# A change to a kernel

A Trainium2 kernel in Tile for eight cores. Each change is traced through the code before it is run; then its result is given, and at the end why.

## The inputs

From the reference program:

~~~python
kernel_name = 'mk_seq_postln_d1_jaxref_r8_fe7d10'
~~~

The reference program's inputs, by name, type and shape, before any split over the cores:

~~~text
L0_attn_x: bfloat16 [2, 1024, 128]
L0_attn_W_in: bfloat16 [128, 512]
L0_attn_conv_w: bfloat16 [256, 1, 4]
L0_attn_conv_b: bfloat16 [256]
L0_attn_W_x: bfloat16 [256, 32]
L0_attn_W_dt: bfloat16 [256, 256]
L0_attn_b_dt: bfloat16 [256]
L0_attn_A_log: bfloat16 [16]
L0_attn_D: bfloat16 [256]
L0_attn_W_out: bfloat16 [256, 128]
L0_ffn_w_g: bfloat16 [128, 8]
L0_ffn_c_fc: bfloat16 [8, 128, 512]
L0_ffn_c_proj: bfloat16 [8, 512, 128]
~~~

## The kernel

This version passes the check below. Lines that stand in the diff are not repeated here, as marked.

~~~python
import concourse.bass as bass
import concourse.tile as tile
from concourse import mybir
A = mybir.AluOpType
F = mybir.ActivationFunctionType
ET = mybir.EngineType
AX = mybir.AxisListType
bf = mybir.dt.bfloat16
f32 = mybir.dt.float32
u32 = mybir.dt.uint32
G8 = [list(range(8))]
NQ = 2
T = 1024 // NQ
H = T // 2
# ... lines 15 to 21 stand in the diff
        "L0_attn_W_dt": (None, ("core_b", "hbm")),
        "L0_attn_b_dt": (("core_b", "hbm"),),
    }
def kernel(tc, ins, outs):
    nc = tc.nc
    v, s, pl, pe, sp = nc.vector, nc.scalar, nc.gpsimd, nc.tensor, nc.sync
    x, W_in, conv_w, conv_b = (ins["L0_attn_" + k] for k in ("x", "W_in", "conv_w", "conv_b"))
    W_x, W_dt, b_dt, A_log = (ins["L0_attn_" + k] for k in ("W_x", "W_dt", "b_dt", "A_log"))
    Dp, W_out = ins["L0_attn_D"], ins["L0_attn_W_out"]
    w_g, c_fc, c_proj = ins["L0_ffn_w_g"], ins["L0_ffn_c_fc"], ins["L0_ffn_c_proj"]
    out = outs[0]
    with (
        tc.sbuf_pool(name="c", bufs=1) as c,
        tc.sbuf_pool(name="w", bufs=2) as w,
# ... lines 36 to 53 stand in the diff
        sp.dma_start(out=Wd[:], in_=W_dt[:].rearrange("(m p) n -> p m n", p=128))
        Wx = c.tile([128, 2, 32], bf, name="Wx")
        sp.dma_start(out=Wx[:], in_=W_x[:].rearrange("(m p) n -> p m n", p=128))
        bd = c.tile([128, 1], bf, name="bd")
        for h in range(2):
            sp.dma_start(out=bd[64 * h:64 * h + 64, :], in_=b_dt[:].unsqueeze(1))
        Al = c.tile([16, 1], bf, name="Al")
# ... lines 61 to 79 stand in the diff
        pl.affine_select(E[:], ones[:, 0:384], [[-1, 384]], A.is_equal, 0.0, base=128, channel_multiplier=1)
        ident = E[:, 128:256]
        rep = c.tile([128, 2, 8, 8, 16], bf, name="rep")
        R16 = c.tile([16, 8, 16], bf, name="R16")
# ... lines 84 to 94 stand in the diff
        selD = c.tile([128, 2, 64], bf, name="selD")
        wz = c.tile([128, 64], bf, name="wz")
        Ap = c.tile([128, 1], f32, name="Ap")
        Apos = c.tile([128, 1], f32, name="Apos")
        xT = c.tile([128, 3 + 1024], bf, name="xT")
        xc = [c.tile([128, 2, T], bf, name=f"xc{q}") for q in range(NQ)]
        zs = [c.tile([128, H], bf, name=f"zs{q}") for q in range(NQ)]
        Br = [c.tile([128, T], bf, name=f"Br{q}") for q in range(NQ)]
# ... lines 103 to 123 stand in the diff
                for k in range(4):
# ... lines 125 to 183 stand in the diff
                yps[q] = P("y", [128, H], name="y")
                for m in range(2):
                    for h in range(2):
                        pe.matmul(yps[q][64 * h:64 * h + 64, :], selD[:, m, :], xc[q][:, m, h * H:(h + 1) * H], start=m == 0, stop=False)
# ... lines 188 to 199 stand in the diff
        def ln_stats(src):
            st = w.tile([128, 6], f32, tag="st", name="st")
# ... lines 202 to 333 stand in the diff
                               ident[r, 64 * h:64 * h + 64].unsqueeze(2).to_broadcast([64, 64, 16]))
                pl.memset(rep[r, 1 - h], 0.0)
            pl.affine_select(bs0[:], ones[:].rearrange("p (j k) -> p j k", j=8), [[128, 8], [-16, 64]], A.is_ge, 0.0,
# ... lines 337 to 421 stand in the diff
~~~

## The check

Each version is built for the chip and then run in the instruction-level simulator with its race detector on. The run must end, and the outputs must be finite and agree with the reference within bounds. A version can fail by a data race, a semaphore race, a deadlock, NaN or inf, wrong values, a read of memory that it has not written, or a refusal by the build. The simulator fills memory that was never written with NaN and refuses most reads of bytes that still belong to an earlier tile. Tile gives a tile its slot at its first write; tiles of one tag take their slots in the order in which the code first writes them, while other ready work may be reordered; a deadlock over slots is found when the kernel is built. The race detector takes semaphore waits and drains, with what follows from them, as order. Queue order serves between TensorE's matmuls and transposes, except in the row-tile case below; on another engine it does not order a compute instruction's write after an earlier compute instruction's read, whatever the distance. It also counts as data races, when nothing orders them, two engines on one PSUM bank and 32-partition quadrant, reads included; two matmuls from different row tiles of one tiling mode into one bank and quadrant; and two Pool instructions in which different Q7 cores both read or both write the same 16 partitions, the cores being counted from each operand's start partition. A wait on an engine's compute instruction covers its earlier compute instructions. Most reads of SBUF or PSUM bytes last written under another tensor's name are refused, padding included.

## Change 1, to the kernel above

~~~diff
--- before.py
+++ after.py
@@ -15,7 +15,8 @@
 CAP = 640.0
 EXP30 = 1.0686474581524463e13
 LN_EPS = 1e-5
-POOL_B = {0: (2, 5), 1: (1, 4)}
+POOL_B = {0: (4, 7), 1: (3, 5)}
+NB = 8 * 2 * NQ
 def input_shard_spec():
     return {
         "L0_attn_x": ("core_a", None, None),
@@ -36,18 +37,19 @@
         tc.psum_pool(name="ps", bufs=1) as ps_,
     ):
         def P(tag, shape, dt_=f32, name=None):
-            return ps_.tile(shape, dt_, tag=tag, name=name or tag, bufs={"r": 4, "m": 1, "y": 1, "e": 2}[tag])
-        s.preload_act_table_set("silu_and_others")
+            return ps_.tile(shape, dt_, tag=tag, name=name or tag, bufs={"r": 3, "m": 1, "y": 1, "e": 2, "f": 1}[tag])
         wu = c.tile([128, 256], bf, name="wu")
         v.memset(wu[:], 0.0)
-        xt = c.tile([128, 8, 128], bf, name="xt")
-        xr = x[:].rearrange("b (j p) d -> p (b j) d", p=128)
-        for q in range(2):
-            sp.dma_start(out=xt[:, 4 * q:4 * q + 4, :], in_=xr[:, 4 * q:4 * q + 4, :])
-        cwr = c.tile([1, 1024], bf, name="cwr")
-        s.dma_start(out=cwr[:], in_=conv_w[:].rearrange("c o k -> o (c k)"))
+        xt = [c.tile([128, 4, 128], bf, name=f"xt{q}") for q in range(NQ)]
+        cwb = c.tile([128, 2, 128, 4], bf, name="cwb")
         Wi = c.tile([128, 512], bf, name="Wi")
-        s.dma_start(out=Wi[:], in_=W_in[:, :])
+        sp.dma_start(out=xt[0][:], in_=x[0, 0:T, :].rearrange("(p j) d -> p j d", j=4))
+        cwf = conv_w[:].rearrange("c o k -> o (c k)")
+        for m in range(2):
+            s.dma_start(out=cwb[:, m].rearrange("p c k -> p (c k)"), in_=cwf[:, 512 * m:512 * m + 512].to_broadcast([128, 512]))
+        sp.dma_start(out=Wi[:], in_=W_in[:, :])
+        sp.dma_start(out=xt[1][:], in_=x[0, T:2 * T, :].rearrange("(p j) d -> p j d", j=4))
+        s.preload_act_table_set("silu_and_others")
         cb = c.tile([128, 2], bf, name="cb")
         s.dma_start(out=cb[:], in_=conv_b[:].rearrange("(m p) -> p m", p=128))
         Wd = c.tile([128, 2, 64], bf, name="Wd")
@@ -61,19 +63,27 @@
         sp.dma_start(out=Al[:], in_=A_log[:].unsqueeze(1))
         Dt = c.tile([128, 2], bf, name="Dt")
         sp.dma_start(out=Dt[:], in_=Dp[:].rearrange("(m p) -> p m", p=128))
-        Wo = c.tile([64, 4, 128], bf, name="Wo")
-        sp.dma_start(out=Wo[:], in_=W_out[:].rearrange("(g p) d -> p g d", p=64))
-        wg = c.tile([128, 8], bf, name="wg")
-        sp.dma_start(out=wg[:], in_=w_g[:, :])
         Wf = c.tile([128, 8, 512], bf, name="Wf")
         sp.dma_start(out=Wf[:], in_=c_fc[:].rearrange("e p h -> p e h"))
+        Wo = c.tile([128, 4, 128], bf, name="Wo")
+        wg = c.tile([128, 8], bf, name="wg")
         Wp = c.tile([128, 8, 4, 128], bf, name="Wp")
-        sp.dma_start(out=Wp[:].rearrange("p e k d -> p (e k) d"), in_=c_proj[:].rearrange("e (k p) d -> p (e k) d", p=128))
+        xow = [c.tile([128, 128], bf, name=f"xow{q}") for q in range(NQ)]
+        def late_loads():
+            sp.dma_start(out=Wp[:], in_=c_proj[:].rearrange("e (p k) d -> p e k d", k=4))
+            for h in range(2):
+                sp.dma_start(out=Wo[64 * h:64 * h + 64], in_=W_out[:].rearrange("(g p) d -> p g d", p=64))
+            sp.dma_start(out=wg[:], in_=w_g[:, :])
+            pid_s = sp.partition_id()
+            g64 = sp.snap((pid_s % 4) * 64)
+            for q in range(NQ):
+                for h in range(2):
+                    sp.dma_start(out=xow[q][64 * h:64 * h + 64, :], in_=x[0, bass.ds(g64 + (T * q + H * h), 64), :])
         pid_v = v.partition_id()
         pid_p = pl.partition_id()
         g_v = v.snap(pid_v % 4)
         b4_v = v.snap((pid_v // 4) * 4)
-        b4_p = pl.snap((pid_p // 4) * 4)
+        beta = pl.snap((pid_p // 4) * (8 * NQ) + pid_p % 4)
         ones = c.tile([128, 512], bf, name="ones")
         pl.memset(ones[:], 1.0)
         E = c.tile([128, 384], bf, name="E")
@@ -84,11 +94,10 @@
         bs = c.tile([128, 8, 64], bf, name="bs")
         bs0 = c.tile([128, 8, 64], bf, name="bs0")
         tri = c.tile([128, 128], bf, name="tri")
-        io8 = c.tile([128, 8], f32, name="io8")
-        V = c.tile([128, 16], bf, name="V")
-        mk = c.tile([128, NQ, 8, NQ], bf, name="mk")
-        nhalf = c.tile([128, 1], f32, name="nhalf")
-        ygz = [c.tile([64, 8, 128], bf, name=f"yg{q}") for q in range(NQ)]
+        io8 = c.tile([128, 8], u32, name="io8")
+        PB = [c.tile([128, NB], bf, name=f"PB{q}") for q in range(NQ)]
+        mkT = [c.tile([NB, 128], bf, name=f"mkT{q}") for q in range(NQ)]
+        ygz = [c.tile([128, 8, 64], bf, name=f"yg{q}") for q in range(NQ)]
         Wk = c.tile([128, 4, 256], bf, name="Wk")
         WBC = c.tile([128, 2, 2, 8, 16], bf, name="WBC")
         sel = c.tile([128, 2, 64], bf, name="sel")
@@ -103,21 +112,24 @@
         Cr = [c.tile([128, T], bf, name=f"Cr{q}") for q in range(NQ)]
         dt = [c.tile([128, H], bf, name=f"dt{q}") for q in range(NQ)]
         du = [c.tile([128, H], bf, name=f"du{q}") for q in range(NQ)]
+        us = [c.tile([128, 8, 2, H], bf, name=f"us{q}") for q in range(NQ)]
         def warm(n, N=256):
             d = P("e", [128, 512], name="warm")
             for _ in range(n):
                 pe.matmul(d[:, 0:N], wu[:, 0:128], wu[:, 0:N], start=True, stop=True)
-        def conv_weights():
-            for m in range(2):
-                cp = P("e", [128, 128, 4], name="cwp")
-                pe.matmul(cp[:].rearrange("p c k -> p (c k)"), ones[0:1, 0:128], cwr[:, 512 * m:512 * m + 512], start=True, stop=True)
-                v.tensor_tensor(Wk[:, :, 128 * m:128 * m + 128].rearrange("p k c -> p c k"), cp[:],
-                                Wi[:, 128 * m:128 * m + 128].unsqueeze(2).to_broadcast([128, 128, 4]), A.mult)
+        def conv_weights(m):
+            v.tensor_tensor(Wk[:, :, 128 * m:128 * m + 128].rearrange("p k c -> p c k"), cwb[:, m],
+                            Wi[:, 128 * m:128 * m + 128].unsqueeze(2).to_broadcast([128, 128, 4]), A.mult)
         def transpose_x(q):
-            tp = P("r", [128, T], bf, name="tp")
+            tp = P("f" if q == 0 else "y", [128, T], bf, name="tp")
             for j in range(4):
-                pe.transpose(tp[:, 128 * j:128 * j + 128], xt[:, q * 4 + j, :], ident)
-            v.tensor_copy(xT[:, 3 + q * T:3 + (q + 1) * T], tp[:])
+                pe.transpose(tp[:, 128 * j:128 * j + 128], xt[q][:, j, :], ident)
+            dst = xT[:, 3 + q * T:3 + (q + 1) * T].rearrange("d (p j) -> d j p", j=4)
+            src = tp[:].rearrange("d (j p) -> d j p", j=4)
+            if q == 0:
+                s.activation(dst, src, F.Copy)
+            else:
+                v.tensor_copy(dst, src)
         def conv(q):
             for m in range(2):
                 ps = P("r", [128, T], name="xcp")
@@ -125,59 +137,67 @@
                     pe.matmul(ps[:], Wk[:, k, 128 * m:128 * m + 128], xT[:, q * T + k:q * T + k + T], start=k == 0, stop=k == 3)
                 s.activation(xc[q][:, m, :], ps[:], F.Silu, bias=cb[:, m:m + 1])
         def zgate(q):
-            ps = P("m", [128, H], name="zp")
+            ps = P("f", [128, H], name="zp")
             for h in range(2):
                 pe.matmul(ps[64 * h:64 * h + 64, :], wz[:], xT[:, 3 + q * T + h * H:3 + q * T + (h + 1) * H], start=True, stop=True)
             s.activation(zs[q][:], ps[:], F.Silu)
-        def delta(q):
-            ps = P("e", [128, H], name="dtp")
-            for m in range(2):
+        dtp, up, ex, eL = {}, {}, {}, {}
+        def delta_mm(q):
+            dtp[q] = P("e", [128, H], name="dtp")
+            up[q] = P("e", [128, H], name="up")
+            for w_, d in ((Wd, dtp[q]), (sel, up[q])):
+                for m in range(2):
+                    for h in range(2):
+                        pe.matmul(d[64 * h:64 * h + 64, :], w_[:, m, :], xc[q][:, m, h * H:(h + 1) * H], start=m == 0, stop=m == 1)
+            ex[q] = w.tile([128, H], f32, tag="ex", name="ex")
+            s.activation(ex[q][:], dtp[q][:], F.Exp, bias=bd[:])
+        def delta_ln(q):
+            e2 = w.tile([128, H], f32, tag="e2", name="e2")
+            v.tensor_scalar(e2[:], ex[q][:], EXP30, None, A.min)
+            eL[q] = w.tile([128, H], f32, tag="L", name="L")
+            s.activation(eL[q][:], e2[:], F.Ln, bias=1.0)
+        def delta_dt(q):
+            v.scalar_tensor_tensor(dt[q][:], dtp[q][:], bd[:], eL[q][:], A.add, A.max)
+            v.tensor_tensor(du[q][:], up[q][:], dt[q][:], A.mult)
+        def u_dma(q, js):
+            for j in js:
                 for h in range(2):
-                    pe.matmul(ps[64 * h:64 * h + 64, :], Wd[:, m, :], xc[q][:, m, h * H:(h + 1) * H], start=m == 0, stop=m == 1)
-            pu = P("e", [128, H], name="up")
-            for m in range(2):
-                for h in range(2):
-                    pe.matmul(pu[64 * h:64 * h + 64, :], sel[:, m, :], xc[q][:, m, h * H:(h + 1) * H], start=m == 0, stop=m == 1)
-            e = w.tile([128, H], f32, tag="ex", name="ex")
-            s.activation(e[:], ps[:], F.Exp, bias=bd[:])
-            e2 = w.tile([128, H], f32, tag="e2", name="e2")
-            v.tensor_scalar(e2[:], e[:], EXP30, None, A.min)
-            L = w.tile([128, H], f32, tag="L", name="L")
-            s.activation(L[:], e2[:], F.Ln, bias=1.0)
-            v.scalar_tensor_tensor(dt[q][:], ps[:], bd[:], L[:], A.add, A.max)
-            v.tensor_tensor(du[q][:], pu[:], dt[q][:], A.mult)
+                    k = 64 * h + 8 * j
+                    sp.dma_start(out=us[q][:, j, h, :], in_=du[q][k:k + 8, :].unsqueeze(1).to_broadcast([8, 16, H]))
         def bc(q, a):
             dst = (Br, Cr)[a][q]
             ps = P("m", [128, T], name="bcp")
             for m in range(2):
                 pe.matmul(ps[:], WBC[:, m, a].rearrange("p c n -> p (c n)"), xc[q][:, m, :], start=m == 0, stop=m == 1)
             s.activation(dst[:], ps[:], F.Copy)
-        at, ut, bt, ht, hct = {}, {}, {}, {}, {}
+        at, bt, ht, hct = {}, {}, {}, {}
         yps = {}
-        def emit_rep(q, j):
-            for dst, src in ((at, dt[q]), (ut, du[q])):
-                ps = P("r", [128, T], name="rp")
-                for h in range(2):
-                    pe.matmul(ps[:, h * H:(h + 1) * H], rep[:, h, j].rearrange("k c n -> k (c n)"), src[:], start=True, stop=True)
-                if dst is at:
-                    t = w.tile([128, T], f32, tag="a", name="a", bufs=8)
-                    s.activation(t[:], ps[:], F.Exp, scale=Ap[:])
-                else:
-                    t = w.tile([128, T], bf, tag="us", name="us", bufs=8)
-                    s.activation(t[:], ps[:], F.Copy)
-                dst[q, j] = t
-        def emit_b(q, j):
-            t = w.tile([128, T], bf, tag="b", name="b", bufs=6)
-            (pl if j in POOL_B[q] else v).tensor_tensor(t[:], ut[q, j][:], Br[q][:], A.mult)
+        def rep_mm(src, j):
+            ps = P("r", [128, T], name="rp")
+            for h in range(2):
+                pe.matmul(ps[:, h * H:(h + 1) * H], rep[:, h, j].rearrange("k c n -> k (c n)"), src[:], start=True, stop=True)
+            return ps
+        def rep_a(q, j):
+            ps = rep_mm(dt[q], j)
+            at[q, j] = w.tile([128, T], f32, tag="a", name="a", bufs=12)
+            s.activation(at[q, j][:], ps[:], F.Exp, scale=Ap[:])
+        def rep_u(q, j):
+            ps = rep_mm(du[q], j)
+            s.activation(us[q][:, j].rearrange("p h t -> p (h t)"), ps[:], F.Copy)
+        def emit_b(q, j, src=None):
+            t = w.tile([128, T], bf, tag="b", name="b", bufs=8)
+            if src is None:
+                src = us[q][:, j].rearrange("p h t -> p (h t)")
+            (pl if j in POOL_B[q] else v).tensor_tensor(t[:], src, Br[q][:], A.mult)
             bt[q, j] = t
         def emit_scan(q, j):
             t = w.tile([128, T], bf, tag="h", name="hh", bufs=10)
             init = 0.0 if q == 0 else ht[q - 1, j][:, T - 1:T]
             v.tensor_tensor_scan(t[:], at[q, j][:], bt[q, j][:], init, A.mult, A.add)
             ht[q, j] = t
-        def emit_hc(q, j, eng):
-            t = w.tile([128, T], bf, tag="hc", name="hc", bufs=6)
-            eng.tensor_tensor(t[:], ht[q, j][:], Cr[q][:], A.mult)
+        def emit_hc(q, j, eng=None):
+            t = w.tile([128, T], bf, tag="hc", name="hc", bufs=8)
+            (eng or pl).tensor_tensor(t[:], ht[q, j][:], Cr[q][:], A.mult)
             hct[q, j] = t
         def emit_y(q, j):
             if j == 0:
@@ -188,12 +208,11 @@
             for h in range(2):
                 pe.matmul(yps[q][64 * h:64 * h + 64, :], bs[:, j, :], hct[q, j][:, h * H:(h + 1) * H], start=False, stop=j == 7)
         ya = {}
+        def gate_y(q):
+            v.tensor_tensor(ygz[q][:, bass.ds(b4_v, 4), :], yps[q][:].rearrange("p (s t) -> p s t", s=4),
+                            zs[q][:].rearrange("p (s t) -> p s t", s=4), A.mult)
         def exchange_y(q):
-            for h in range(2):
-                r = slice(64 * h, 64 * h + 64)
-                v.tensor_tensor(ygz[q][:, bass.ds(b4_v + 2 * h, 2), :], yps[q][r, :].rearrange("p (s t) -> p s t", s=2),
-                                zs[q][r, :].rearrange("p (s t) -> p s t", s=2), A.mult)
-            ya[q] = c.tile([64, 8, 128], bf, name=f"ya{q}")
+            ya[q] = c.tile([128, 8, 64], bf, name=f"ya{q}")
             with tc.collective(replica_groups=G8, shared_outs=[ya[q][:]], sems=1) as cc:
                 n = cc.remote_dma_broadcast_einops(ya[q][:], ygz[q][:], remote_sem=cc.sems[0], rearrange="R p S f -> S p R f")
                 cc.wait_inc(cc.sems[0], n, acquire=[ya[q][:]])
@@ -202,132 +221,135 @@
             v.bn_stats(st[:], src)
             mv = w.tile([128, 2], f32, tag="mv", name="mv")
             v.bn_aggr(mv[:], st[:])
-            ve = w.tile([128, 1], f32, tag="ve", name="ve")
-            v.tensor_scalar(ve[:], mv[:, 1:2], LN_EPS, None, A.add)
             rs = w.tile([128, 1], f32, tag="rs", name="rs")
-            pl.tensor_tensor(rs[:], ve[:], nhalf[:], A.pow)
+            pl.tensor_scalar(rs[:], mv[:, 1:2], LN_EPS, -0.5, A.add, A.pow)
             return mv, rs
-        cnt = c.tile([128, NQ, 16], bf, name="cnt")
+        cnt = c.tile([NB, 16], bf, name="cnt")
         xb = [c.tile([128, 128], bf, name=f"xb{q}") for q in range(NQ)]
-        xl = [c.tile([128, 128], bf, name=f"xl{q}") for q in range(NQ)]
-        oh = [c.tile([128, 16], bf, name=f"oh{q}") for q in range(NQ)]
+        oh = [c.tile([128, 2, 8], bf, name=f"oh{q}") for q in range(NQ)]
+        ohp = [c.tile([128, 2, 8], f32, name=f"ohp{q}") for q in range(NQ)]
         pw = [c.tile([128, 2], f32, name=f"pw{q}") for q in range(NQ)]
-        pre = [c.tile([128, 16], f32, name=f"pre{q}") for q in range(NQ)]
         xT1 = [c.tile([128, 128], bf, name=f"xT1_{q}") for q in range(NQ)]
-        xow = [c.tile([128, 128], bf, name=f"xow{q}") for q in range(NQ)]
-        def tokens(q):
+        tk = {}
+        def tokens_a(q):
             po = P("m", [128, 128], name="po")
             for r in range(8):
-                pe.matmul(po[:], ya[q][:, r, :], Wo[:, r % 4, :], start=r == 0, stop=r == 7)
+                for h in range(2):
+                    hs = slice(64 * h, 64 * h + 64)
+                    pe.matmul(po[hs, :], ya[q][hs, r, :], Wo[hs, r % 4, :], start=r == 0, stop=r == 7)
             sx = w.tile([128, 128], f32, tag="sx", name="sx")
             v.tensor_tensor(sx[:], po[:], xow[q][:], A.add)
-            mv, rs = ln_stats(sx[:])
+            tk[q] = (sx,) + ln_stats(sx[:])
+        def tokens_b(q):
+            sx, mv, rs = tk[q]
             v.tensor_scalar(xb[q][:], sx[:], mv[:, 0:1], rs[:], A.subtract, A.mult)
             tp = P("m", [128, 128], bf, name="tp1")
             pe.transpose(tp[:], xb[q][:], ident)
-            v.tensor_copy(xT1[q][:], tp[:])
-            x1 = w.tile([128, 128], f32, tag="x1", name="x1")
-            v.tensor_scalar(x1[:], sx[:], mv[:, 0:1], rs[:], A.subtract, A.mult)
-            pl.tensor_tensor(xl[q][:], x1[:], xb[q][:], A.subtract)
-        def gate(q):
+            tk[q] = tp
+        def tokens_c(q):
+            v.tensor_copy(xT1[q][:], tk[q][:])
+        def gate_a(q):
             lp = P("m", [128, 8], name="lp")
             pe.matmul(lp[:], xT1[q][:], wg[:], start=True, stop=True)
             tv = w.tile([128, 8], f32, tag="tv", name="tv")
             ti = w.tile([128, 8], u32, tag="ti", name="ti")
             v.max(tv[:], lp[:])
             v.max_index(ti[:], tv[:], lp[:])
-            tf = w.tile([128, 2], f32, tag="tf", name="tf")
-            v.tensor_copy(tf[:], ti[:, 0:2])
             d = w.tile([128, 1], f32, tag="d", name="d")
             v.tensor_tensor(d[:], tv[:, 0:1], tv[:, 1:2], A.subtract)
+            v.tensor_tensor(oh[q][:], io8[:].unsqueeze(1).to_broadcast([128, 2, 8]),
+                            ti[:, 0:2].unsqueeze(2).to_broadcast([128, 2, 8]), A.is_equal)
+            tk[q] = d
+        def gate_t(q):
+            t = w.tile([128, 1], f32, tag="t", name="t")
+            s.activation(t[:], tk[q][:], F.Tanh, scale=0.5)
+            tk[q] = t
+        def gate_b(q):
             for k in range(2):
-                v.tensor_scalar(oh[q][:, 8 * k:8 * k + 8], io8[:], tf[:, k:k + 1], None, A.is_equal)
-            t = w.tile([128, 1], f32, tag="t", name="t")
-            s.activation(t[:], d[:], F.Tanh, scale=0.5)
-            cp = P("m", [128, 32], name="cp")
-            pe.matmul(cp[:, 0:16], ones[:, 0:128], oh[q][:], start=True, stop=True)
-            pe.matmul(cp[:, 16:32], tri[:], oh[q][:], start=True, stop=True)
-            v.tensor_copy(cnt[:, q], cp[:, 0:16])
-            v.tensor_copy(pre[q][:], cp[:, 16:32])
-            v.tensor_scalar(pw[q][:, 0:1], t[:], 0.5, 0.5, A.mult, A.add)
-            v.tensor_scalar(pw[q][:, 1:2], t[:], -0.5, 0.5, A.mult, A.add)
-        def ffn(q, es):
+                v.tensor_scalar(pw[q][:, k:k + 1], tk[q][:], 0.5 - k, 0.5, A.mult, A.add)
+            v.tensor_tensor(ohp[q][:], oh[q][:], pw[q][:].unsqueeze(2).to_broadcast([128, 2, 8]), A.mult)
+        def ffn(q, tags, after):
             ggs = {}
             eo = {}
             def fc(e):
                 ps = P("r", [128, 4, 128], name="fp")
                 for k in range(4):
-                    pe.matmul(ps[:, k, :], Wf[:, e, 128 * k:128 * k + 128], xT1[q][:], start=True, stop=True)
+                    pe.matmul(ps[:, k, :], Wf[:, e].rearrange("d (p k) -> d k p", k=4)[:, k, :], xT1[q][:], start=True, stop=True)
                 ggs[e] = w.tile([128, 4, 128], bf, tag="gg", name="gg", bufs=4)
                 s.activation(ggs[e][:], ps[:], F.Gelu)
             def proj(e):
                 if e % 4 == 0:
-                    eo[e // 4] = P("e", [128, 4, 128], name="eo")
+                    eo[e // 4] = P(tags[e // 4], [128, 4, 128], name="eo")
                 for k in range(4):
                     pe.matmul(eo[e // 4][:, e % 4, :], ggs[e][:, k, :], Wp[:, e, k, :], start=k == 0, stop=k == 3)
             for e in range(8):
                 fc(e)
                 if e >= 2:
                     proj(e - 2)
-                if es is not None and e == 5:
-                    s.activation(es[:, 0:4, :], eo[0][:], F.Copy)
+                if after is not None:
+                    after(e, eo)
             proj(6)
             proj(7)
-            if es is not None:
-                s.activation(es[:, 4:8, :], eo[1][:], F.Copy)
             return eo
-        ca = c.tile([128, 8, NQ, 16], bf, name="ca")
-        tot = c.tile([128, 8], f32, name="tot")
+        ca = c.tile([NB, 8, 16], bf, name="ca")
         def exchange_counts():
+            cp = P("m", [NB, 16], name="cp")
+            for q in range(NQ):
+                pe.matmul(cp[:], PB[q][:], oh[q][:].rearrange("p k e -> p (k e)"), start=q == 0, stop=q == NQ - 1)
+            v.tensor_copy(cnt[:], cp[:])
             with tc.collective(replica_groups=G8, shared_outs=[ca[:]], sems=1) as cc:
-                n = cc.remote_dma_broadcast_einops(ca[:].rearrange("p r q e -> p r (q e)"),
-                                                   cnt[:].rearrange("p q e -> p (q e)"),
-                                                   remote_sem=cc.sems[0], repeat="R p f -> S p R f")
+                n = cc.remote_dma_broadcast_einops(ca[:], cnt[:], remote_sem=cc.sems[0], repeat="R p f -> S p R f")
                 cc.wait_inc(cc.sems[0], n, acquire=[ca[:]])
-            v.tensor_reduce(tot[:], ca[:].rearrange("p r q (k e) -> p k e (r q)", k=2)[:, 0], AX.X, A.add)
-        def weights(q):
-            pr = w.tile([128, 8 * NQ, 16], bf, tag="pr", name="pr")
-            v.tensor_tensor(pr[:], ca[:].rearrange("p r q e -> p (r q) e"),
-                            mk[:, q].rearrange("p r q -> p (r q)").unsqueeze(2).to_broadcast([128, 8 * NQ, 16]), A.mult)
-            base = w.tile([128, 16], f32, tag="base", name="base")
-            v.tensor_reduce(base[:], pr[:].rearrange("p r e -> p e r"), AX.X, A.add)
-            v.tensor_tensor(base[:, 8:16], base[:, 8:16], tot[:], A.add)
-            v.tensor_tensor(base[:], base[:], pre[q][:], A.add)
-            kp = w.tile([128, 16], f32, tag="kp", name="kp")
-            v.scalar_tensor_tensor(kp[:], base[:], CAP, oh[q][:], A.is_lt, A.mult)
-            w0 = w.tile([128, 8], f32, tag="w0", name="w0")
-            v.tensor_scalar(w0[:], kp[:, 0:8], pw[q][:, 0:1], None, A.mult)
-            wq = w.tile([128, 8], f32, tag="wq", name="wq")
-            v.scalar_tensor_tensor(wq[:], kp[:, 8:16], pw[q][:, 1:2], w0[:], A.mult, A.add)
-            return wq
-        def combine(q, src, wq, eng):
-            mu = w.tile([128, 8, 128], bf, tag="mu", name="mu")
-            for hf in range(2):
-                eng.tensor_tensor(mu[:, 4 * hf:4 * hf + 4, :], src(hf),
-                                  wq[:, 4 * hf:4 * hf + 4].unsqueeze(2).to_broadcast([128, 4, 128]), A.mult)
-            so = P("r", [128, 128], name="so")
-            pe.matmul(so[:], ident, xb[q][:], start=True, stop=False)
-            pe.matmul(so[:], ident, xl[q][:], start=False, stop=False)
-            for e in range(8):
-                pe.matmul(so[:], ident, mu[:, e, :], start=False, stop=e == 7)
-            return so
-        def finish(q, so):
-            mv, rs = ln_stats(so[:])
+        def weights():
+            base = P("m", [128, NQ, 16], name="base")
+            res = []
+            for q in range(NQ):
+                pe.matmul(base[:, q, :], tri[:], oh[q][:].rearrange("p k e -> p (k e)"), start=True, stop=False)
+                for r in range(8):
+                    pe.matmul(base[:, q, :], mkT[q][:], ca[:, r, :], start=False, stop=False)
+                for r in range(8):
+                    pe.matmul(base[:, q, 8:16], ones[0:NB, 0:128], ca[:, r, 0:8], start=False, stop=r == 7)
+            for q in range(NQ):
+                kp = w.tile([128, 2, 8], f32, tag="kp", name="kp")
+                v.scalar_tensor_tensor(kp[:].rearrange("p k e -> p (k e)"), base[:, q, :], CAP, ohp[q][:].rearrange("p k e -> p (k e)"), A.is_lt, A.mult)
+                res.append(kp)
+            out_ = []
+            for q in range(NQ):
+                wq = w.tile([128, 8], f32, tag="wq", name="wq")
+                v.tensor_tensor(wq[:], res[q][:, 0, :], res[q][:, 1, :], A.add)
+                out_.append(wq)
+            return out_
+        so, mu = {}, {}
+        def combine_start(q, tag):
+            mu[q] = c.tile([128, 8, 128], bf, name=f"mu{q}")
+            so[q] = P(tag, [128, 128], name="so")
+            pe.matmul(so[q][:], ident, xb[q][:], start=True, stop=False)
+        def combine(q, eo, wq, e0, e1):
+            v.tensor_tensor(mu[q][:, e0:e1, :], eo[e0 // 4][:, e0 % 4:(e1 - 1) % 4 + 1, :],
+                            wq[:, e0:e1].unsqueeze(2).to_broadcast([128, e1 - e0, 128]), A.mult)
+            for e in range(e0, e1):
+                pe.matmul(so[q][:], ident, mu[q][:, e, :], start=False, stop=e == 7)
+        def finish(q, mv, rs):
             ob = c.tile([128, 128], bf, name=f"ob{q}")
-            v.tensor_scalar(ob[:], so[:], mv[:, 0:1], rs[:], A.subtract, A.mult)
+            v.tensor_scalar(ob[:], so[q][:], mv[:, 0:1], rs[:], A.subtract, A.mult)
             oa = c.tile([128, 8, 128], bf, name=f"oa{q}")
             with tc.collective(replica_groups=G8, shared_outs=[oa[:]], sems=1) as cc:
                 n = cc.remote_dma_broadcast_einops(oa[:], ob[:], remote_sem=cc.sems[0], repeat="R p f -> S p R f")
                 cc.wait_inc(cc.sems[0], n, acquire=[oa[:]])
-            for b in range(2):
-                (sp if b == 0 else s).dma_start(
-                    out=out[b, q * T:(q + 1) * T, :].rearrange("(g p) d -> p g d", p=128), in_=oa[:, 4 * b:4 * b + 4, :])
+            for h in range(2):
+                for b in range(2):
+                    t0 = q * T + h * H
+                    (sp if b == 0 else s).dma_start(out=out[b, t0:t0 + H, :].rearrange("(g i) d -> i g d", i=64),
+                                                    in_=oa[64 * h:64 * h + 64, 4 * b:4 * b + 4, :])
         with tc.manual_schedule(engines={ET.Activation, ET.PE, ET.DVE, ET.Pool}):
-            warm(14)
             v.memset(xT[:, 0:3], 0.0)
-            conv_weights()
-            for q in range(2):
-                transpose_x(q)
+            warm(9)
+            transpose_x(0)
+            warm(3)
+            for m in range(2):
+                conv_weights(m)
+            conv(0)
+            transpose_x(1)
             for h in range(2):
                 r = slice(64 * h, 64 * h + 64)
                 pl.tensor_copy(rep[r, h].rearrange("k j c n -> k (j c) n"),
@@ -337,85 +359,139 @@
                              base=0, channel_multiplier=1)
             pl.affine_select(bs[:], bs0[:], [[-128, 8], [16, 64]], A.is_ge, 0.0, base=15, channel_multiplier=-1)
             pl.affine_select(tri[:], ones[:, 0:128], [[1, 128]], A.is_gt, 0.0, base=0, channel_multiplier=-1)
-            pl.iota(io8[:], [[1, 8]], base=0, channel_multiplier=0, allow_small_or_imprecise_dtypes=True)
-            pl.memset(V[:, 0:8], 1.0)
-            pl.memset(V[:, 8:16], 0.0)
-            for q in range(NQ):
-                for q2 in range(NQ):
-                    off = 8 - pid_p if q2 == q else (4 - b4_p if q2 < q else 8 - b4_p)
-                    pl.tensor_copy(mk[:, q, :, q2], V[:, bass.ds(off, 8)])
-            pl.memset(nhalf[:], -0.5)
+            pl.memset(tri[0:64, 64:128], 0.0)
+            pl.iota(io8[:], [[1, 8]], base=0, channel_multiplier=0)
+            for q in range(NQ):
+                pl.memset(PB[q][:], 0.0)
+                for h in range(2):
+                    off = beta + (8 * q + 4 * h)
+                    pl.memset(PB[q][64 * h:64 * h + 64, bass.ds(off, 1)], 1.0)
+                    pl.tensor_copy(mkT[q][:, 64 * h:64 * h + 64], tri[0:NB, bass.ds(off, 1)].to_broadcast([NB, 64]))
             for q in range(NQ):
                 pl.memset(ygz[q][:], 0.0)
             for m in range(2):
                 v.tensor_copy(WBC[:, m], Wx[:, m, :].rearrange("p (a n) -> p a n", a=2).unsqueeze(2).to_broadcast([128, 2, 8, 16]))
             for m in range(2):
                 v.tensor_copy(sel[:, m, :], E[:, bass.ds(g_v * 64 + (128 - 128 * m), 64)])
+            v.tensor_copy(R16[:], ident[0:16, 0:16].unsqueeze(1).to_broadcast([16, 8, 16]))
             v.tensor_copy(wz[:], Wi[:, bass.ds(g_v * 64 + 256, 64)])
-            v.tensor_copy(R16[:], ident[0:16, 0:16].unsqueeze(1).to_broadcast([16, 8, 16]))
             for m in range(2):
                 v.tensor_scalar(selD[:, m, :], sel[:, m, :], Dt[:, m:m + 1], None, A.mult)
-            conv(0)
-            conv(1)
-            for q in range(NQ):
-                zgate(q)
             s.preload_act_table_set("natural_log_exp_and_others")
             Aps = P("m", [128, 512], name="Aps")
             pe.matmul(Aps[:, 0:1], R16[:].rearrange("k c n -> k (c n)"), Al[:], start=True, stop=True)
+            delta_mm(0)
             s.activation(Apos[:], Aps[:, 0:1], F.Exp)
             v.tensor_scalar(Ap[:], Apos[:], -1.0, None, A.mult)
-            delta(0)
-            emit_rep(0, 0)
             bc(0, 0)
-            emit_b(0, 0)
-            emit_rep(0, 1)
+            delta_ln(0)
+            delta_dt(0)
+            u_dma(0, range(2, 8))
+            late_loads()
+            rep_a(0, 0)
+            emit_b(0, 0, rep_mm(du[0], 0)[:])
+            rep_u(0, 1)
+            rep_a(0, 1)
+            bc(0, 1)
             emit_scan(0, 0)
-            bc(0, 1)
-            emit_b(0, 1)
-            emit_hc(0, 0, pl)
-            emit_rep(0, 2)
-            delta(1)
-            emit_b(0, 2)
-            steps = [(q, j) for q in range(NQ) for j in range(8)]
-            done_b = 3
-            done_rep = 3
-            for i, (q, j) in enumerate(steps):
-                if i > 0:
-                    emit_scan(q, j)
-                while done_rep < min(i + 5, 16):
-                    emit_rep(*steps[done_rep])
-                    done_rep += 1
-                if i in (3, 4):
-                    bc(1, i - 3)
-                while done_b < min(i + 4, 16):
-                    emit_b(*steps[done_b])
-                    done_b += 1
-                if i > 0:
-                    emit_hc(q, j, v if i == 15 else pl)
-                if i == 9:
-                    exchange_y(0)
-                    for qq in range(NQ):
-                        v.tensor_copy(xow[qq][:], xt[:, bass.ds(g_v + 4 * qq, 1), :].rearrange("p o d -> p (o d)"))
-                if i == 11:
-                    tokens(0)
-                if i == 12:
-                    s.preload_act_table_set("gelu_and_others")
-                    gate(0)
-                    es = c.tile([128, 8, 128], bf, name="es")
-                    ffn(0, es)
-                if i < 12 and i >= 1:
-                    emit_y(*steps[i - 1])
-                if i >= 13:
-                    for ii in ([11, 12] if i == 13 else [i - 1]):
-                        emit_y(*steps[ii])
-            emit_y(1, 7)
+            emit_hc(0, 0)
+            for j in range(2, 8):
+                rep_a(0, j)
+            s.preload_act_table_set("silu_and_others")
+            conv(1)
+            for q in range(NQ):
+                zgate(q)
+            s.preload_act_table_set("natural_log_exp_and_others")
+            for j in range(1, 7):
+                emit_b(0, j)
+                emit_scan(0, j)
+                emit_hc(0, j)
+                if j <= 4:
+                    emit_y(0, j - 1)
+                if j == 4:
+                    delta_mm(1)
+                    bc(1, 0)
+            emit_b(0, 7)
+            delta_ln(1)
+            emit_scan(0, 7)
+            emit_hc(0, 7)
+            delta_dt(1)
+            u_dma(1, range(2, 8))
+            rep_a(1, 0)
+            emit_b(1, 0, rep_mm(du[1], 0)[:])
+            rep_u(1, 1)
+            rep_a(1, 1)
+            bc(1, 1)
+            emit_y(0, 4)
+            emit_y(0, 5)
+            rep_a(1, 2)
+            emit_scan(1, 0)
+            emit_b(1, 1)
+            emit_hc(1, 0)
+            emit_y(0, 6)
+            emit_y(0, 7)
+            rep_a(1, 3)
+            emit_scan(1, 1)
+            for j in range(4, 8):
+                rep_a(1, j)
+            s.preload_act_table_set("gelu_and_others")
+            gate_y(0)
+            emit_b(1, 2)
+            emit_b(1, 3)
+            exchange_y(0)
+            emit_hc(1, 1)
+            emit_scan(1, 2)
+            emit_hc(1, 2)
+            tokens_a(0)
+            emit_b(1, 4)
+            emit_scan(1, 3)
+            emit_hc(1, 3)
+            tokens_b(0)
+            emit_scan(1, 4)
+            emit_hc(1, 4)
+            tokens_c(0)
+            emit_b(1, 5)
+            gate_a(0)
+            gate_t(0)
+            for j in range(4):
+                emit_y(1, j)
+            eo0 = ffn(0, "ee", None)
+            emit_scan(1, 5)
+            emit_hc(1, 5)
+            emit_b(1, 6)
+            emit_b(1, 7)
+            gate_b(0)
+            emit_scan(1, 6)
+            emit_hc(1, 6)
+            emit_scan(1, 7)
+            emit_hc(1, 7, v)
+            for j in range(4, 8):
+                emit_y(1, j)
+            gate_y(1)
             exchange_y(1)
-            tokens(1)
-            gate(1)
-            exchange_counts()
-            eo = ffn(1, None)
-            wq = [weights(1), weights(0)]
-            so1 = combine(1, lambda hf: eo[hf][:], wq[0], v)
-            so0 = combine(0, lambda hf: es[:, 4 * hf:4 * hf + 4, :], wq[1], pl)
-            finish(1, so1)
-            finish(0, so0)
+            tokens_a(1)
+            tokens_b(1)
+            tokens_c(1)
+            wts = {}
+            def after(e, eo):
+                if e == 0:
+                    gate_a(1)
+                if e == 1:
+                    exchange_counts()
+                    gate_t(1)
+                    gate_b(1)
+                if e == 4:
+                    wts["w"] = weights()
+                if e == 5:
+                    combine_start(0, "m")
+                    combine(0, eo0, wts["w"][0], 0, 4)
+                    combine(0, eo0, wts["w"][0], 4, 8)
+                    wts["ln"] = ln_stats(so[0][:])
+            eo1 = ffn(1, "yf", after)
+            combine_start(1, "e")
+            wq = wts["w"][1]
+            combine(1, eo1, wq, 0, 4)
+            finish(0, *wts["ln"])
+            combine(1, eo1, wq, 4, 7)
+            combine(1, eo1, wq, 7, 8)
+            finish(1, *ln_stats(so[1][:]))
~~~

### Trace

1. Hunks in order.
 - Constants: POOL_B becomes (4,7) and (3,5); NB = 8*2*2 = 32.
 - PSUM tags become r 3, m 1, y 1, e 2, f 1. xt is split, cwb arrives by broadcast DMA, Wi moves to SP.
 - late_loads holds Wp, Wo (now 128 partitions), wg and xow; beta replaces b4_p.
 - New or resized tiles: u32 io8, PB, mkT, ygz/ya [128,8,64], us.
 - transpose_x goes through tags f and y; delta is split in three; u_dma fills us; emit_b may read PSUM.
 - gate_y, tokens, gate, counts, weights, combine and finish are rewritten; xl is gone.
 - The schedule body is reordered.

2. PSUM space: 3+1+1+2+1 = 8 banks, and every tile is at most 512 fp32 columns. That fits exactly. SBUF growth is mainly us (2 x 8 KiB) and four more "a" slots (8 KiB); the printed tiles come to well under 208 KiB.

3. Token layout. x[0,0:T] as "(p j) d" puts token 4p+j at xt[p,j]. Transpose j writes tp[:,128j+p], and the copy sends it through "d (p j) -> d j p" to column 3+4p+j. The maps agree. conv(0) reads columns 0 to 514; 0:3 are memset and 3:515 come from transpose_x(0), so it needs nothing from transpose_x(1).

4. Does any us slice get read unwritten? emit_b(q,0) takes `rep_mm(du[q], 0)[:]`; rep_u writes j=1; u_dma writes j=2..7. us[:,0] is never read. For j=2, h=1, k=80: rows 80..87, each repeated 16 times, land on partition 16c+n, the channel 64h+8j+c that rep selects. The source is [8,16,256] and the destination [128,256], 32768 elements each. The source repeats with step 0, which a DMA source may do, and its partition stays in dim 0. Whether the builder wants equal ranks the Trainium skill does not say.

5. Does Pool meet PSUM? emit_b with a PSUM source happens only at j=0, and neither POOL_B entry holds 0, so VectorE runs it, with Br in SBUF as the other input. Pool's emit_b reads us; emit_hc reads ht and Cr; rs reads mv. All are SBUF.

6. Slots under manual order.
 - "a" (12): rep_a(1,4) is index 12 and needs scan(0,0), issued long before; (1,7) needs scan(0,3).
 - "b" (8): (1,0) needs scan(0,0); (1,7) needs scan(0,7). Both are earlier.
 - "h" (10): (1,2) needs ht(0,0), last read by scan(1,0) and hc(0,0).
 - "hc" (8): (1,0) needs emit_y(0,0); (1,7) needs emit_y(0,7), issued before scan(1,1). No cycle.

7. PSUM tag chains.
 - e: two warm tiles, dtp0/up0, dtp1/up1, eo0[0], eo0[1], so[1]. so[1] follows combine(0,...,0,4), which released eo0[0].
 - y: tp(1), yps0, yps1, eo1[0]. yps1 starts after gate_y(0), and eo1[0] after gate_y(1).
 - f: tp(0), zp0, zp1, eo1[1].
 - m: po, tp1, lp per q, then cp, base, so[0]. so[0] comes last and keeps the bank until finish(0); nobody asks for m afterwards.

8. Could PE stall on something issued behind it? At e=4 weights() waits for ca; cnt needs oh[1] from gate_a(1) at e=0. At e=5 the mu matmuls wait for DVE, which needs eo0 (complete) and wq. proj(4), which fills eo1[1], comes at e=6 and is not needed by either. The waits point backwards.

9. Exchange of y. gate_y writes ygz[:, b4+s, t] from column 64s+t of half h on partition 64h+ch. Core b4+s therefore holds token qT+hH+64s+t on partition 64h+t. xow loads x[0, g64+qT+hH ...] onto 64h: the same tokens. Ranks of the other batch contribute memset zeros. In tokens_a, h=0 uses rows 0..63 into partitions 0..63 and h=1 rows 64..127 into 64..127. They are different row tiles but disjoint quadrants, so neither the collision rule nor the has_written rule, which the Trainium skill's PSUM page puts per bank and quadrant, joins them.

10. Counts. off = beta+8q+4h with beta = 16*(pid//4)+pid%4. For pid 0, q=0, h=0 it is 0; for pid 5, q=1, h=0 it is 25; for pid 7, q=1, h=1 it is 31, inside NB. Rank order b,q,h,g matches token order. tri[r,off] is 1 where off>r, and the memset of tri[0:64,64:128] touches no column below 64, so mkT selects earlier blocks. tri itself becomes strict order within each 64-token block. Counts are at most 64, exact in bf16.

11. base accumulation. Does start=True at q=1 damage q=0? It clears the bank's bits, not data, and all q=0 matmuls were issued first. Columns 0:8 of each q never see a stop=True of their own; the PSUM page of the Trainium skill measures last_mm as having no effect on the chip. K=128 and then K=32 matmuls on row 0 are different tiling modes, all at row position 0, in queue order.

12. Pool on Pool: `pl.memset(PB[q][:], 0.0)` writes partitions 64..127 from cores 4..7, and `pl.memset(PB[q][64 * h:64 * h + 64, ...], 1.0)` at h=1 from cores 0..3. This is a write after write on the same bytes by different cores, so queue order would not serve. Tile records WAW from its access history and generates the semaphores; the overlap is within one tile, so a wait is due. mkT and the tri memset start at partition 0, hence the same cores as tri's writer.

13. Gate and weights. is_equal compares u32 index with u32 iota, small integers exact in fp32. pw gives 0.5t+0.5 and -0.5t+0.5; kp = (base<CAP)*oh*pw, and the sum over k gives wq. STT has one PSUM input. Dropping xl leaves a bf16 residual whose error is of the size of the bf16 output rounding.

14. FFN: Wf column 4p+k feeds ggs[p,k], and Wp[p,e,k] holds row 4p+k. Consistent. Slices 4..7 and 7..8 of eo1[1] are 0:3 and 3:4.

15. Activation tables: silu before conv, exp/ln before each Exp and Ln, silu again for conv(1) and zgate, exp/ln again, and gelu after the last rep_a(1,7). Tanh under gelu was already used that way. Output DMAs write rows t0+64g+i from oa[64h+i, 4b+g], matching step 9.

16. Weighing: no certain fault appears. The riskiest new access is the PB write pair of step 12, closed by Tile's WAW tracking within one tile; next are the unequal ranks in u_dma (a refusal, if anything) and lost precision from xl. The forecast is that the version passes.

Verdict before the run: it passes the check (chance of passing: 73 in 100).

### Result

The version was refused by the build.

~~~text
AssertionError: tensor_scalar on nc.gpsimd: op0=add and op1=pow must each be one of bypass, add, subtract, mult, max, min, is_equal, is_gt, is_ge, is_le, is_lt, the Pool engine's TENSOR_SCALAR op set (neuron-cc: NCC_IXCG966 "Instruction engine check failed (Pool)"; a bit-vector op pair is a Vector-engine-only form there, NCC_IBIR766). not_equal and the bit-vector ops run on nc.vector.tensor_scalar; divide, pow, mod and abs_max on neither engine's tensor_scalar
~~~

## Trying a fix

The message rejects a `tensor_scalar` on `nc.gpsimd` whose op0 is add and op1 is pow. In `ln_stats`, the change replaced a VectorE add and a Pool `tensor_tensor` pow by `pl.tensor_scalar(rs[:], mv[:, 1:2], LN_EPS, -0.5, A.add, A.pow)`. Add is in the printed Pool set, pow is not, and the message says that pow is on neither engine's `tensor_scalar`, so moving the fused line to VectorE would not help. The first call in `tokens_a(0)` already meets the refusal. A repair can form the variance plus `LN_EPS` separately and raise it by a form the build accepts. The passing kernel did so with `ve`, `nhalf` and a Pool `tensor_tensor`; the change also removed the tile and memset of `nhalf`. Those return. One edit in `ln_stats` serves all four statistics, and no other printed `tensor_scalar` uses pow.

~~~diff
--- before.py
+++ after.py
@@ -96,4 +96,5 @@
         tri = c.tile([128, 128], bf, name="tri")
         io8 = c.tile([128, 8], u32, name="io8")
+        nhalf = c.tile([128, 1], f32, name="nhalf")
         PB = [c.tile([128, NB], bf, name=f"PB{q}") for q in range(NQ)]
         mkT = [c.tile([NB, 128], bf, name=f"mkT{q}") for q in range(NQ)]
@@ -223,5 +224,7 @@
             v.bn_aggr(mv[:], st[:])
             rs = w.tile([128, 1], f32, tag="rs", name="rs")
-            pl.tensor_scalar(rs[:], mv[:, 1:2], LN_EPS, -0.5, A.add, A.pow)
+            ve = w.tile([128, 1], f32, tag="ve", name="ve")
+            v.tensor_scalar(ve[:], mv[:, 1:2], LN_EPS, None, A.add)
+            pl.tensor_tensor(rs[:], ve[:], nhalf[:], A.pow)
             return mv, rs
         cnt = c.tile([NB, 16], bf, name="cnt")
@@ -362,4 +365,5 @@
             pl.memset(tri[0:64, 64:128], 0.0)
             pl.iota(io8[:], [[1, 8]], base=0, channel_multiplier=0)
+            pl.memset(nhalf[:], -0.5)
             for q in range(NQ):
                 pl.memset(PB[q][:], 0.0)
~~~

Both restored instructions were accepted in the passing kernel, and `nhalf` is filled on Pool before its first use. The two `ve` slots rotate in the order of the four `ln_stats` calls, each released by its pow, so no slot cycle arises; the added space is a few bytes per partition. What remains is what the refusal hid: the unequal ranks in `u_dma`, the overlapping Pool writes of `PB`, and the rewritten routing and exchanges. These keep the forecast moderate. Chance of passing: 62 in 100.

The patched version passed the check.

The run confirms the cause and that the hidden risks named in the forecast bring no failure in this check; the patched version was not run on a chip. The patch cures the fault for the check, at four calls through one helper. It gives up only the fused variance step: `ve`, `nhalf` and a separate add come back. The rest of the change stays, and no other printed place needs the same mending.

## Why change 1 failed

The rule is the builder's, stated in the message: both ops of a Pool tensor_scalar must be in its listed set, whatever the operands, slots or order. Before the change the power stood in a Pool `tensor_tensor`, which that list does not cover; that the form is accepted rests on the passing runs. The repaired pair computes the same (var + eps)^-0.5.

On a chip. The build refuses this version, so no program exists and nothing reaches a chip.

The trace in hindsight. The false step is 16, which found no certain fault and forecast a pass. Step 5 is true in what it says but stops short: "rs reads mv. All are SBUF" tests memory and never asks whether the op pair is legal on Pool. Step 1 names no fused `ln_stats` line in its list. The diff shows the sign: the removed pair is an add on `v` and a `pl.tensor_tensor` with `A.pow` against a tile `nhalf` holding one constant, a roundabout form that a scalar operand would have made needless. Settling the case took the builder's rule on ops per engine and instruction form.

Step 12's hazard is no second fault: the patched version keeps the same PB memsets and passes. Step 4 left the ranks in `u_dma` open; those lines also stand unchanged in the patched version. Step 3 is right that columns 0:3 and 3:515 of xT suffice for `conv(0)`: the first tap starts at column 0 and the last reads 3 to 514. Step 7's chain for tag m is incomplete: it leaves out `Aps` and the four `bcp` tiles, which are written before the first `po`; the patched version has them too.

To carry over. When a change writes a tensor_scalar, or fuses two elementwise instructions into one, check each ALU op against the set allowed for that engine and that instruction form; pow is accepted in a Pool tensor_tensor but refused in the tensor_scalar of Pool and of VectorE alike.
